# A change to a kernel

A Trainium2 kernel in raw Bass. Each change is traced through the code before it is run; then its result is given, and at the end why.

## The inputs

From the reference program:

~~~python
kernel_name = 'mk_seq_preln_d1_jaxref_r4_9e2440'
~~~

The reference program's inputs, by name, type and shape:

~~~text
L0_attn_x: float32 [2, 1024, 512]
L0_attn_wq: float32 [512, 512]
L0_attn_wk: float32 [512, 128]
L0_attn_wv: float32 [512, 128]
L0_attn_wo: float32 [512, 512]
L0_ffn_gate_W_packed: int32 [4096, 256]
L0_ffn_gate_scales: float32 [4096, 16]
L0_ffn_up_W_packed: int32 [4096, 256]
L0_ffn_up_scales: float32 [4096, 16]
L0_ffn_down_W_packed: int32 [512, 2048]
L0_ffn_down_scales: float32 [512, 128]
~~~

## The kernel

This version passes the check below. Parts that the changes do not touch are left out, as marked.

~~~python
from contextlib import ExitStack
import concourse.bass as bass
import numpy as np
from concourse import mybir
F32 = mybir.dt.float32
F32R = mybir.dt.float32r
BF16 = mybir.dt.bfloat16
FP8 = mybir.dt.float8e5
I32 = mybir.dt.int32
U32 = mybir.dt.uint32
ALU = mybir.AluOpType
ACT = mybir.ActivationFunctionType
AX_X = mybir.AxisListType.X
P = 128
B, T, D = 2, 1024, 512
HEADS, KV_HEADS, HD = 16, 4, 32
REP = HEADS // KV_HEADS
KV = KV_HEADS * HD
MLP, QBLOCK = 4096, 32
TILES = B * T // P
QT_TILES = T // P
DC = D // P
BANK = 512
EPS = 1e-5
MASKED = -1e30
GELU_C, GELU_A = 0.7978845608028654, 0.044715
GROUP = 2 * P
GROUPS = MLP // GROUP
CHUNKS = B * T // BANK
WORDS = D // 2 * GROUP // P
CODE_SCALE = float(2 ** 14)
class Slots:
    def __init__(self, count, period, first, lag):
        self.count, self.period, self.first, self.lag = count, period, first, lag
    def run(self, eng, emit):
        loops = (self.count - self.first) // self.period
        for j in range(self.first):
            emit(0, j)
        with eng.Fori(0, loops) as k:
            for j in range(self.first, self.first + self.period):
                emit(k, j)
        for j in range(self.first, self.count + self.lag - loops * self.period):
            emit(loops, j)
    def live(self, k, j):
        return not isinstance(k, int) or 0 <= self.period * k + j < self.count
def wait(eng, sem, value):
    if not isinstance(value, int) or value > 0:
        eng.wait_ge(sem, value)
def block_kernel(nc, x_in, wq_in, wk_in, wv_in, wo_in, rope_in, codes_in, scales_in, out):
    with ExitStack() as ctx:
        def sem(name):
            return ctx.enter_context(nc.semaphore(name))
        def in_scope(scope):
            return lambda name, cols, dt=F32: scope.enter_context(nc.sbuf_tensor(name, [P, cols], dt))
        sb = in_scope(ctx)
        x_res = sb("x_res", TILES * D)
        ident = sb("ident", P)
        ident_bf = sb("ident_bf", P, BF16)
        causal = sb("causal", P, BF16)
        stats = sb("stats", 2 * 6)
# ... lines 61 to 67 left out
        neg_max = sb("neg_max", 4)
        row_sum = sb("row_sum", 2 * REP)
        inv_sum = sb("inv_sum", REP)
        with ExitStack() as scope_c:
            sb = in_scope(scope_c)
            q_nat = sb("q_nat", KV_HEADS * TILES * P)
# ... lines 74 to 76 left out
            with ExitStack() as scope_ab:
                sb = in_scope(scope_ab)
                v_nat = sb("v_nat", KV_HEADS * TILES * HD)
                k_stack = sb("k_stack", KV_HEADS * TILES * P, F32R)
                with ExitStack() as scope_a:
                    sb = in_scope(scope_a)
                    W = D + 2 * KV
# ... lines 84 to 94 left out
                probs = [sb(f"probs{r}", T) for r in range(4)]
                probs_t = [sb(f"probs_t{r}", BANK) for r in range(4)]
                q_parts = [sb(f"q_parts{r}", REP * 4 * HD, F32R) for r in range(2)]
                q_stack = [sb(f"q_stack{r}", REP * P, F32R) for r in range(2)]
# ... lines 99 to 110 left out
        sb = in_scope(ctx)
# ... lines 112 to 116 left out
        psum = ctx.enter_context(nc.psum_tensor("psum", [P, 8 * BANK], F32))
        def bank(n, cols=BANK, at=0):
            return psum[:, n * BANK + at:n * BANK + at + cols]
        x_in_dma = [sem("x_in_dma0"), sem("x_in_dma1")]
        w_dma, rope_dma, wo_dma = sem("w_dma"), sem("rope_dma"), sem("wo_dma")
        consts = sem("consts")
# ... lines 123 to 126 left out
        a_qkv_ps, a_qkv_sb, a_rope, a_rotated, a_k_hi, a_k_parts, a_kt_ps, a_kt_sb = (sem("a_" + n) for n in (
            "qkv_ps", "qkv_sb", "rope", "rotated", "k_hi", "k_parts", "kt_ps", "kt_sb"))
        b_q_hi, b_q_parts, b_qt_ps, b_qt_sb = sem("b_q_hi"), sem("b_q_parts"), sem("b_qt_ps"), sem("b_qt_sb")
        b_scores, b_max, b_exp, b_pt_ps, b_pt_act, b_pt_dve, b_pv, b_inv, b_out = (sem("b_" + n) for n in (
            "scores", "max", "exp", "pt_ps", "pt_act", "pt_dve", "pv", "inv", "out"))
# ... lines 132 to 142 left out
        def wait_apart(eng, sem, value):
            wait(eng, sem, value)
            if not isinstance(value, int):
                eng.sem_inc(passed[eng.engine])
        def f32(ap):
            return ap.bitcast(F32)
        def by_g(ap, cols):
            return ap.rearrange("p (g c) -> p g c", g=KV_HEADS, c=cols)
        A = Slots(TILES, period=4, first=6, lag=4)
        def x_tile(t):
            return x_res[:, bass.ds(t * D, D)]
        PAIR_STEPS = QT_TILES * REP
        BS = Slots(KV_HEADS * B * PAIR_STEPS, period=PAIR_STEPS, first=8, lag=4)
        def step(k, j):
            s = j % PAIR_STEPS
            return k + j // PAIR_STEPS, s // REP, s % REP, PAIR_STEPS * k + j
        def n_parts(i):
            return -(-(i + 1) // 4)
        PAIR_PARTS = REP * sum(n_parts(i) for i in range(QT_TILES))
        def part(k, j, c=0):
            s = j % PAIR_STEPS
            before = sum(n_parts(r // REP) for r in range(s)) + c
            return PAIR_PARTS * (k + j // PAIR_STEPS) + before, before
        def evacuated(eng, k, j, c, ago):
            n, r = part(k, j, c)
            half = PAIR_PARTS // 2 * (k + j // PAIR_STEPS) + (r - ago) // 2 + 1
            wait(eng, b_pt_dve if (r - ago) % 2 else b_pt_act, half)
        C = Slots(TILES, period=2, first=6, lag=4)
        GROUP_ITEMS = CHUNKS * 2
        DS = Slots(GROUPS * GROUP_ITEMS, period=2 * GROUP_ITEMS, first=GROUP_ITEMS, lag=2)
        PIECE_AT = {2: 0, 4: 1, 6: 2}
        def piece(k, j):
            if j % GROUP_ITEMS in PIECE_AT and DS.live(k, j + GROUP_ITEMS):
                m = PIECE_AT[j % GROUP_ITEMS]
                g = j // GROUP_ITEMS + 1
                return m, g % 2, 6 * k + 3 * g + m
            return None
        def columns(buf, m):
            return buf[:, m * 2 * WORDS:(m + 1) * 2 * WORDS]
        block = ctx.enter_context(nc.Block())
        @block.sync
        def _(sp):
            for u in range(TILES // 2):
                wait(sp, x_in_dma[u % 2], 16 * (u // 2))
                sp.dma_start(x_res[:, u * 2 * D:(u + 1) * 2 * D].rearrange("p (n d) -> p n d", n=2),
                             x_in[u * 2 * P:(u + 1) * 2 * P, :].rearrange("(n p) d -> p n d", p=P)
                             ).then_inc(x_in_dma[u % 2], 16)
            sp.wait_ge(a_kt_sb, TILES)
            sp.wait_ge(a_k_parts, TILES)
            sp.dma_start(wo_raw[:].rearrange("p (c n) -> p c n", c=DC),
                         wo_in.rearrange("(c p) n -> p c n", p=P)).then_inc(wo_dma, 16)
            sp.wait_ge(b_out, KV_HEADS * TILES)
            sp.wait_ge(wo_lo_done, 1)
            def load_group(g):
                sp.dma_start(codes[:], codes_in[bass.ds(g, 1), :, :].rearrange("g p w -> (g p) w")
                             ).then_inc(codes_dma, 16)
                sp.dma_start(scales[:], scales_in[bass.ds(g, 1), :, :].rearrange("g s w -> (g s) w").unsqueeze(1)
                             .broadcast_to([P // 16, 16, 3 * WORDS])).then_inc(scales_dma, 16)
            load_group(0)
            with sp.Fori(1, GROUPS) as g:
                sp.wait_ge(d_w, g * 3)
                load_group(g)
            for j in range(CHUNKS):
                sp.wait_ge(d_acc, 4 * ((GROUPS - 1) * CHUNKS + j + 1))
                sp.dma_start(out[j * BANK:(j + 1) * BANK, :].rearrange("(n p) d -> p n d", p=P),
                             x_res[:, j * 4 * D:(j + 1) * 4 * D].rearrange("p (n d) -> p n d", n=4)
                             ).then_inc(out_dma, 16)
            sp.wait_ge(out_dma, 16 * CHUNKS)
        @block.gpsimd
        def _(pool):
            passed[pool.engine] = waits_of_pool
            pool.memset(minus_half[:], -0.5).then_inc(consts, 1)
            pool.memset(ident[:], 0.0).then_inc(consts, 1)
            pool.memset(ident_bf[:], 0.0).then_inc(consts, 1)
            pool.memset(causal[:], 0.0).then_inc(consts, 1)
            pool.wait_ge(consts, 4)
            for m in (ident, ident_bf):
                pool.affine_select(out=m[:], in_=m[:], compare_op=ALU.not_equal, fill=1.0, base=0,
                                   pattern=[[-1, P]], channel_multiplier=1).then_inc(consts, 1)
            pool.affine_select(out=causal[:], in_=causal[:], compare_op=ALU.is_ge, fill=MASKED, base=0,
                               pattern=[[-1, P]], channel_multiplier=1).then_inc(consts, 1)
            def inverse_deviation(t, r, mean_sem, veps_sem, rstd_sem):
                wait_apart(pool, mean_sem, t + 1)
                pool.tensor_scalar(var_eps[:, r:r + 1], mean_var[:, 2 * r + 1:2 * r + 2], EPS, None,
                                   ALU.add).then_inc(veps_sem, 1)
                pool.wait_ge(veps_sem, t + 1)
                pool.tensor_tensor(rstd[:, r:r + 1], var_eps[:, r:r + 1], minus_half[:],
                                   ALU.pow).then_inc(rstd_sem, 1)
            def slot_a(k, j):
# ... lines 232 to 234 left out
                if A.live(k, j - 3):
                    t, r = t - 3, (j - 3) % 2
                    wait_apart(pool, a_rope, t + 1)
                    wait_apart(pool, a_k_hi, t - 1)
# ... lines 239 to 251 left out
                    parts = k_parts[r][:].rearrange("p (g s d) -> p g s d", g=KV_HEADS, s=4)
                    twice = k_nat[r][:].rearrange("p (g d) -> p g d", d=HD).unsqueeze(2).broadcast_to(
                        [P, KV_HEADS, 2, HD])
                    pool.tensor_copy(parts[:, :, 0:2, :], twice).then_inc(a_k_hi, 1)
                    pool.wait_ge(a_k_hi, t + 1)
                    pool.tensor_tensor(parts[:, :, 2:4, :], twice, f32(parts[:, :, 0:2, :]),
                                       ALU.subtract).then_inc(a_k_parts, 1)
            A.run(pool, slot_a)
            pool.wait_ge(a_kt_sb, TILES)
            units = Slots(KV_HEADS * TILES, period=2, first=2, lag=0)
            def unit(k, j):
                u, r = 2 * k + j, j % 2
                wait_apart(pool, b_qt_ps, u - 1)
                parts = q_parts[r][:].rearrange("p (h a s d) -> p h a s d", h=REP, a=2, s=2)
                twice = q_nat[:, bass.ds(u * P, P)].rearrange("p (h d) -> p h d", h=REP).unsqueeze(2).broadcast_to(
                    [P, REP, 2, HD])
                pool.tensor_copy(parts[:, :, :, 0, :], twice).then_inc(b_q_hi, 1)
                wait_apart(pool, b_q_hi, u + 1)
                pool.tensor_tensor(parts[:, :, :, 1, :], twice, f32(parts[:, :, :, 0, :]),
                                   ALU.subtract).then_inc(b_q_parts, 1)
            units.run(pool, unit)
            pool.wait_ge(b_out, KV_HEADS * TILES)
            def weights_low(m, buf, n):
                pool.wait_ge(d_w_hi, n + 1)
                pool.tensor_tensor(columns(wg_lo[buf], m), w_full[:], f32(columns(wg_hi[buf], m)),
                                   ALU.subtract).then_inc(d_w_lo, 1)
# ... lines 278 to 289 left out
            def slot_d(k, j):
                s = DS.period * k + j
                if p := piece(k, j):
                    weights_low(*p)
                if DS.live(k, j):
                    pool.wait_ge(d_y_hi, s + 1)
                    pool.tensor_tensor(act_lo[j % 4][:], y_buf[j % 2][:], f32(act_hi[j % 4][:]),
                                       ALU.subtract).then_inc(d_y_lo, 1)
            DS.run(pool, slot_d)
        @block.scalar
        def _(act):
# ... lines 301 to 328 left out
            act.wait_ge(wo_dma, 16)
            act.activation(wo_hi[:], wo_raw[:], ACT.Copy).then_inc(wo_hi_done, 1)
            def queries_out(r, u):
                act.wait_ge(b_qt_ps, u + 1)
                wait(act, b_scores, REP * (u - 1))
                act.activation(q_stack[r][:], bank(7), ACT.Copy).then_inc(b_qt_sb, 1)
            queries_out(0, 0)
            def slot_b(k, j):
                if BS.live(k, j):
                    _, i, h, s = step(k, j)
                    keys = (i + 1) * P
                    u = QT_TILES * k + j // REP
                    act.wait_ge(b_max, s + 1)
                    if not isinstance(k, int) or s >= 4:
                        wait(act, b_pt_ps, part(k, j - 3)[0])
                    if h == 0:
                        wait(act, b_out, u - 1)
                    act.activation(probs[j % 4][:, 0:keys], psum[:, j % 2 * 2 * BANK:j % 2 * 2 * BANK + keys], ACT.Exp,
                                   bias=neg_max[:, j % 4:j % 4 + 1],
                                   accum_out=row_sum[:, (i % 2) * REP + h:(i % 2) * REP + h + 1]).then_inc(b_exp, 1)
                if BS.live(k, j - 2):
                    _, i, h, s = step(k, j - 2)
                    for c in range(n_parts(i)):
                        n, r = part(k, j - 2, c)
                        if r % 2 == 0:
                            cols = min(i + 1 - 4 * c, 4) * P
                            act.wait_ge(b_pt_ps, n + 1)
                            wait(act, b_pv, n - 3)
                            act.activation(probs_t[r % 4][:, 0:cols], bank(4, cols), ACT.Copy).then_inc(b_pt_act, 1)
                if j % REP == 1 and BS.live(k, j + 3):
                    queries_out((j + 3) // REP % 2, QT_TILES * k + (j + 3) // REP)
            BS.run(act, slot_b)
            def weights_high(m, buf, n):
                act.wait_ge(d_w, n + 1)
                act.activation(columns(wg_hi[buf], m), w_full[:], ACT.Copy).then_inc(d_w_hi, 1)
# ... lines 364 to 396 left out
        def _(dve):
            passed[dve.engine] = waits_of_dve
            def moments(t, r, r4, stats_sem, mean_sem):
                st = stats[:, 6 * r:6 * r + 6]
                dve.bn_stats(st, x_tile(t)).then_inc(stats_sem, 1)
                wait_apart(dve, stats_sem, t + 1)
                dve.bn_aggr(mean_var[:, 2 * r4:2 * r4 + 2], st).then_inc(mean_sem, 1)
            def normalise(t, r, r4, xn_sem):
                dve.tensor_scalar(xn[r][:], x_tile(t), mean_var[:, 2 * r4:2 * r4 + 1], rstd[:, r4:r4 + 1],
                                  ALU.subtract, ALU.mult).then_inc(xn_sem, 1)
# ... lines 407 to 436 left out
            dve.wait_ge(wo_hi_done, 1)
            dve.tensor_tensor(wo_lo[:], wo_raw[:], f32(wo_hi[:]), ALU.subtract).then_inc(wo_lo_done, 1)
            def slot_b(k, j):
                if BS.live(k, j):
                    _, i, h, s = step(k, j)
                    dve.wait_ge(b_scores, s + 1)
                    dve.tensor_reduce(neg_max[:, j % 4:j % 4 + 1],
                                      psum[:, j % 2 * 2 * BANK:j % 2 * 2 * BANK + (i + 1) * P],
                                      axis=AX_X, op=ALU.max, negate=True).then_inc(b_max, 1)
                if BS.live(k, j - 2):
                    _, i, h, s = step(k, j - 2)
                    for c in range(n_parts(i)):
                        n, r = part(k, j - 2, c)
                        if r % 2 == 1:
                            cols = min(i + 1 - 4 * c, 4) * P
                            dve.wait_ge(b_pt_ps, n + 1)
                            wait(dve, b_pv, n - 3)
                            dve.tensor_copy(probs_t[r % 4][:, 0:cols], bank(5, cols)).then_inc(b_pt_dve, 1)
                if j % REP == 3 and BS.live(k, j - 4):
                    _, i, h, s = step(k, j - 4)
                    u = QT_TILES * k + (j - 4) // REP
                    dve.wait_ge(b_pv, part(k, j - 3)[0])
                    dve.reciprocal(inv_sum[:], row_sum[:, (i % 2) * REP:(i % 2 + 1) * REP]).then_inc(b_inv, 1)
                    dve.wait_ge(b_inv, u + 1)
                    dve.tensor_tensor(q_nat[:, bass.ds(u * P, P)].rearrange("p (h d) -> p h d", d=HD),
                                      bank(6, P).rearrange("p (h d) -> p h d", d=HD),
                                      inv_sum[:].unsqueeze(2).broadcast_to([P, REP, HD]), ALU.mult
                                      ).then_inc(b_out, 1)
            BS.run(dve, slot_b)
            def unpack(m, n, group_count):
                if m == 0:
                    dve.wait_ge(codes_dma, group_count)
                    dve.wait_ge(scales_dma, group_count)
                words = codes[:, m * WORDS:(m + 1) * WORDS].bitcast(U32)
                dve.tensor_scalar(bits_a[:], words, 12, 0xF0000, ALU.logical_shift_left,
                                  ALU.bitwise_and).then_inc(d_bits, 1)
                dve.wait_ge(d_bits, 4 * n + 1)
                dve.scalar_tensor_tensor(bits_b[:], words, 0xF, bits_a[:], ALU.bitwise_and,
                                         ALU.bitwise_or).then_inc(d_bits, 1)
                dve.wait_ge(d_bits, 4 * n + 2)
                dve.scalar_tensor_tensor(bits_a[:], bits_b[:], 3, bits_b[:], ALU.logical_shift_left,
                                         ALU.bitwise_or).then_inc(d_bits, 1)
                dve.wait_ge(d_bits, 4 * n + 3)
                dve.tensor_scalar(bits_b[:], bits_a[:], 1, 0x008E008E, ALU.logical_shift_left,
                                  ALU.bitwise_and).then_inc(d_bits, 1)
                wait_apart(dve, d_bits, 4 * n + 4)
                wait_apart(dve, d_w_lo, n)
                value = bits_b[:].bitcast(FP8).rearrange("p (w b) -> p b w", b=4)
                for nibble in range(2):
                    last = dve.scalar_tensor_tensor(w_full[:, nibble * WORDS:(nibble + 1) * WORDS],
                                                    value[:, 2 * nibble, :], CODE_SCALE,
                                                    scales[:, m * WORDS:(m + 1) * WORDS], ALU.mult, ALU.mult)
                last.then_inc(d_w, 1)
# ... lines 490 to 536 left out
        def _(pe):
            pe.wait_ge(consts, 7)
            pe.wait_ge(w_lo_done, 1)
            def split_product(dst, lhs, rhs, first=True, last=True, n=DC):
                for c in range(n):
                    for q, (a, b) in enumerate(((0, 0), (0, 1), (1, 0))):
                        mm = pe.matmul(dst, lhs(a, c), rhs(b, c), start=first and c == 0 and q == 0,
                                       stop=last and c == n - 1 and q == 2)
                return mm
# ... lines 546 to 571 left out
            A.run(pe, slot_a)
            pe.wait_ge(a_kt_sb, TILES)
            def queries(r, u):
                pe.wait_ge(b_q_parts, u + 1)
                wait(pe, b_qt_sb, u)
                for h in range(REP):
                    tr = pe.transpose(bank(7, P, h * P), f32(q_parts[r][:, h * P:(h + 1) * P]), ident[:])
                tr.then_inc(b_qt_ps, 1)
            queries(0, 0)
            def slot_b(k, j):
                if BS.live(k, j):
                    pair, i, h, s = step(k, j)
                    keys = (i + 1) * P
                    if h == 0:
                        pe.wait_ge(b_qt_sb, QT_TILES * k + j // REP + 1)
                    wait(pe, b_exp, s - 1)
                    lhs = q_stack[i % 2][:, h * P:(h + 1) * P]
                    for at in range(0, keys, BANK):
                        n = min(keys - at, BANK)
                        diagonal = at + n == keys
                        pe.matmul(bank(j % 2 * 2 + at // BANK, n), lhs,
                                  k_stack[:, bass.ds(pair * T + at, n)], start=True, stop=not diagonal)
                        if diagonal:
                            mm = pe.matmul(bank(j % 2 * 2 + at // BANK, P, n - P), ident_bf[:], causal[:],
                                           start=False, stop=True)
                    mm.then_inc(b_scores, 1)
                if j % REP == 1 and BS.live(k, j + 3):
                    queries((j + 3) // REP % 2, QT_TILES * k + (j + 3) // REP)
                if BS.live(k, j - 2):
                    pair, i, h, s = step(k, j - 2)
                    pe.wait_ge(b_exp, s + 1)
                    for c in range(n_parts(i)):
                        n, r = part(k, j - 2, c)
                        evacuated(pe, k, j - 2, c, 2)
                        for kb in range(4 * c, min(4 * c + 4, i + 1)):
                            tr = pe.transpose(bank(4 + r % 2, P, kb % 4 * P),
                                              probs[(j - 2) % 4][:, kb * P:(kb + 1) * P], ident[:])
                        tr.then_inc(b_pt_ps, 1)
                if BS.live(k, j - 3):
                    pair, i, h, s = step(k, j - 3)
                    if h == 0:
                        wait(pe, b_out, QT_TILES * k + (j - 3) // REP)
                    for c in range(n_parts(i)):
                        n, r = part(k, j - 3, c)
                        evacuated(pe, k, j - 3, c, 0)
                        for kb in range(4 * c, min(4 * c + 4, i + 1)):
                            mm = pe.matmul(bank(6, HD, h * HD), probs_t[r % 4][:, kb % 4 * P:(kb % 4 + 1) * P],
                                           v_nat[:, bass.ds(pair * QT_TILES * HD + kb * HD, HD)],
                                           start=h == 0 and kb == 0, stop=h == REP - 1 and kb == i,
                                           skip_group_check=True)
                        mm.then_inc(b_pv, 1)
# ... lines 623 to 684 left out
def rope_tables():
    freqs = (1.0 / np.float32(10000.0) ** (np.arange(0, HD, 2, dtype=np.float32) / np.float32(HD))).astype(np.float32)
    angle = np.arange(T, dtype=np.float32)[:, None] * freqs[None, :]
    cos, sin = np.cos(angle), np.sin(angle)
    q = np.concatenate([cos, cos, sin, -sin], axis=1)
    return np.concatenate([q, q / np.float32(np.sqrt(HD))], axis=1).astype(np.float32)
def kernel(**inputs):
# ... lines 692 to 694 left out
    pair, blocks = P, GROUP // QBLOCK
# ... lines 696 to 710 left out
    args = [nc.dram_tensor(f"in_{n}", v.shape, mybir.dt.from_np(v.dtype), kind="ExternalInput").ap()
            for n, v in arrays.items()]
    out = nc.dram_tensor("out", (B * T, D), F32, kind="ExternalOutput").ap()
# ... lines 714 to 717 left out
~~~

## The check

Each version is built for the chip and then run in the instruction-level simulator with its race detector on. The run must end, and the outputs must be finite and agree with the reference within bounds. A version can fail by a data race, a semaphore race, a deadlock, NaN or inf, wrong values, a read of memory that it has not written, or a refusal by the build. The simulator fills memory that was never written with NaN and refuses most reads of bytes that still belong to an earlier tile.

## Change 1, to the kernel above

~~~diff
--- before.py
+++ after.py
@@ -23,6 +23,7 @@
 BANK = 512
 EPS = 1e-5
 MASKED = -1e30
+VW = 2 * HD + 1
 GELU_C, GELU_A = 0.7978845608028654, 0.044715
 GROUP = 2 * P
 GROUPS = MLP // GROUP
@@ -57,6 +58,7 @@
         ident = sb("ident", P)
         ident_bf = sb("ident_bf", P, BF16)
         causal = sb("causal", P, BF16)
+        causal_t = sb("causal_t", BANK, BF16)
         stats = sb("stats", 2 * 6)
         mean_var = sb("mean_var", 4 * 2)
         var_eps = sb("var_eps", 4)
@@ -65,9 +67,10 @@
         xn = [sb(f"xn{r}", D) for r in range(2)]
         lhs_hi = [sb(f"lhs_hi{r}", D, F32R) for r in range(2)]
         lhs_lo = [sb(f"lhs_lo{r}", D, F32R) for r in range(2)]
-        neg_max = sb("neg_max", 4)
-        row_sum = sb("row_sum", 2 * REP)
-        inv_sum = sb("inv_sum", REP)
+        neg_part = [sb(f"neg_part{r}", REP * 2) for r in range(2)]
+        neg_max = sb("neg_max", REP)
+        max_parts = [sb(f"max_parts{r}", REP * 2, F32R) for r in range(2)]
+        inv_sum = [sb(f"inv_sum{r}", REP) for r in range(2)]
         with ExitStack() as scope_c:
             sb = in_scope(scope_c)
             q_nat = sb("q_nat", KV_HEADS * TILES * P)
@@ -92,10 +95,16 @@
                     k_parts = [sb(f"k_parts{r}", 4 * KV, F32R) for r in range(2)]
                 sb = in_scope(scope_ab)
                 wo_raw = sb("wo_raw", DC * D)
-                probs = [sb(f"probs{r}", T) for r in range(4)]
-                probs_t = [sb(f"probs_t{r}", BANK) for r in range(4)]
+                k_blocks = sb("k_blocks", T, F32R)
+                v_blocks = sb("v_blocks", QT_TILES * VW, F32R)
+                probs = [sb(f"probs{r}", BANK) for r in range(4)]
+                probs_hi = [sb(f"probs_hi{r}", BANK, F32R) for r in range(4)]
+                probs_lo = [sb(f"probs_lo{r}", BANK, F32R) for r in range(4)]
+                out_t = [sb(f"out_t{r}", BANK) for r in range(2)]
+                part_hi = [sb(f"part_hi{r}", P) for r in range(2)]
+                part_lo = [sb(f"part_lo{r}", P) for r in range(2)]
                 q_parts = [sb(f"q_parts{r}", REP * 4 * HD, F32R) for r in range(2)]
-                q_stack = [sb(f"q_stack{r}", REP * P, F32R) for r in range(2)]
+                q_stack = [sb(f"q_stack{r}", REP * P, F32R) for r in range(4)]
             with ExitStack() as scope_d:
                 sb = in_scope(scope_d)
                 xt_hi = sb("xt_hi", DC * B * T, F32R)
@@ -127,8 +136,14 @@
         a_qkv_ps, a_qkv_sb, a_rope, a_rotated, a_k_hi, a_k_parts, a_kt_ps, a_kt_sb = (sem("a_" + n) for n in (
             "qkv_ps", "qkv_sb", "rope", "rotated", "k_hi", "k_parts", "kt_ps", "kt_sb"))
         b_q_hi, b_q_parts, b_qt_ps, b_qt_sb = sem("b_q_hi"), sem("b_q_parts"), sem("b_qt_ps"), sem("b_qt_sb")
-        b_scores, b_max, b_exp, b_pt_ps, b_pt_act, b_pt_dve, b_pv, b_inv, b_out = (sem("b_" + n) for n in (
-            "scores", "max", "exp", "pt_ps", "pt_act", "pt_dve", "pv", "inv", "out"))
+        b_by_query, b_part_max, b_max, b_max_hi, b_max_parts, b_mt_ps, b_mt_sb = (sem("b_" + n) for n in (
+            "by_query", "part_max", "max", "max_hi", "max_parts", "mt_ps", "mt_sb"))
+        b_by_key, b_exp, b_pv = sem("b_by_key"), sem("b_exp"), sem("b_pv")
+        b_hi = [sem("b_hi_even"), sem("b_hi_odd")]
+        b_lo = [sem("b_lo_even"), sem("b_lo_odd")]
+        b_k_block, b_v_hi, b_v_block = sem("b_k_block"), sem("b_v_hi"), sem("b_v_block")
+        b_out_sb, b_out_ps, b_inv, b_scaled, b_out = (sem("b_" + n) for n in (
+            "out_sb", "out_ps", "inv", "scaled", "out"))
         c_attn, c_at_ps, c_at_hi, c_at_lo, c_proj, c_x, c_stats, c_mean, c_veps, c_rstd, c_xn, c_xt_ps, c_xt_hi, \
             c_xt_lo = (sem("c_" + n) for n in ("attn", "at_ps", "at_hi", "at_lo", "proj", "x", "stats", "mean",
                                                "veps", "rstd", "xn", "xt_ps", "xt_hi", "xt_lo"))
@@ -151,22 +166,31 @@
         A = Slots(TILES, period=4, first=6, lag=4)
         def x_tile(t):
             return x_res[:, bass.ds(t * D, D)]
-        PAIR_STEPS = QT_TILES * REP
-        BS = Slots(KV_HEADS * B * PAIR_STEPS, period=PAIR_STEPS, first=8, lag=4)
-        def step(k, j):
-            s = j % PAIR_STEPS
-            return k + j // PAIR_STEPS, s // REP, s % REP, PAIR_STEPS * k + j
+        PAIR_CHUNKS = QT_TILES * (QT_TILES + 1) // 2
+        UNITS = KV_HEADS * B * QT_TILES
+        BS = Slots(KV_HEADS * B * PAIR_CHUNKS, period=PAIR_CHUNKS, first=10, lag=7)
+        FIRST_CHUNK = [i * (i + 1) // 2 for i in range(QT_TILES + 1)]
+        def chunk(k, j):
+            c = j % PAIR_CHUNKS
+            i = max(i for i in range(QT_TILES) if FIRST_CHUNK[i] <= c)
+            pair = k + j // PAIR_CHUNKS
+            return pair, i, c - FIRST_CHUNK[i], QT_TILES * pair + i, PAIR_CHUNKS * k + j
+        def unit_ahead(pair, i, ahead):
+            pair, i = pair + (i + ahead) // QT_TILES, (i + ahead) % QT_TILES
+            u = QT_TILES * pair + i
+            return None if isinstance(u, int) and u >= UNITS else (pair, i, u)
         def n_parts(i):
-            return -(-(i + 1) // 4)
-        PAIR_PARTS = REP * sum(n_parts(i) for i in range(QT_TILES))
-        def part(k, j, c=0):
-            s = j % PAIR_STEPS
-            before = sum(n_parts(r // REP) for r in range(s)) + c
-            return PAIR_PARTS * (k + j // PAIR_STEPS) + before, before
-        def evacuated(eng, k, j, c, ago):
-            n, r = part(k, j, c)
-            half = PAIR_PARTS // 2 * (k + j // PAIR_STEPS) + (r - ago) // 2 + 1
-            wait(eng, b_pt_dve if (r - ago) % 2 else b_pt_act, half)
+            return -(-(i + 1) * P // BANK)
+        PARTS_BEFORE = [REP * sum(n_parts(a) for a in range(i)) for i in range(QT_TILES + 1)]
+        def parts(pair, i):
+            at = [(h, c) for h in range(REP) for c in range(n_parts(i))]
+            return [(PARTS_BEFORE[-1] * pair + PARTS_BEFORE[i] + n, n % 2, h, c, c * BANK,
+                     min((i + 1) * P - c * BANK, BANK)) for n, (h, c) in enumerate(at)]
+        def parts_ahead(pair, i, kb):
+            if not (unit := unit_ahead(pair, i, 2)):
+                return None, []
+            p = parts(*unit[:2])
+            return unit, p[len(p) * kb // (i + 1):len(p) * (kb + 1) // (i + 1)]
         C = Slots(TILES, period=2, first=6, lag=4)
         GROUP_ITEMS = CHUNKS * 2
         DS = Slots(GROUPS * GROUP_ITEMS, period=2 * GROUP_ITEMS, first=GROUP_ITEMS, lag=2)
@@ -179,6 +203,9 @@
             return None
         def columns(buf, m):
             return buf[:, m * 2 * WORDS:(m + 1) * 2 * WORDS]
+        CONSTS_A = 13
+        def half_count(k, j):
+            return PAIR_CHUNKS // 2 * k + j // 2 + 1
         block = ctx.enter_context(nc.Block())
         @block.sync
         def _(sp):
@@ -215,12 +242,21 @@
             pool.memset(ident[:], 0.0).then_inc(consts, 1)
             pool.memset(ident_bf[:], 0.0).then_inc(consts, 1)
             pool.memset(causal[:], 0.0).then_inc(consts, 1)
-            pool.wait_ge(consts, 4)
+            pool.memset(causal_t[:], 0.0).then_inc(consts, 1)
+            for r in range(2):
+                first = by_g(k_parts[r][:], P)[:, :, 0:HD]
+                pool.memset(f32(first), 0.0).then_inc(consts, 1)
+            pool.wait_ge(consts, 7)
+            for r in range(2):
+                pool.memset(f32(by_g(k_parts[r][:], P)[:, :, 0:2]), 1.0).then_inc(consts, 1)
             for m in (ident, ident_bf):
                 pool.affine_select(out=m[:], in_=m[:], compare_op=ALU.not_equal, fill=1.0, base=0,
                                    pattern=[[-1, P]], channel_multiplier=1).then_inc(consts, 1)
             pool.affine_select(out=causal[:], in_=causal[:], compare_op=ALU.is_ge, fill=MASKED, base=0,
                                pattern=[[-1, P]], channel_multiplier=1).then_inc(consts, 1)
+            causal_t3 = causal_t[:].rearrange("p (h q) -> p h q", h=REP)
+            pool.affine_select(out=causal_t3, in_=causal_t3, compare_op=ALU.is_ge, fill=MASKED, base=0,
+                               pattern=[[0, REP], [1, P]], channel_multiplier=-1).then_inc(consts, 1)
             def inverse_deviation(t, r, mean_sem, veps_sem, rstd_sem):
                 wait_apart(pool, mean_sem, t + 1)
                 pool.tensor_scalar(var_eps[:, r:r + 1], mean_var[:, 2 * r + 1:2 * r + 2], EPS, None,
@@ -235,7 +271,7 @@
                 if A.live(k, j - 3):
                     t, r = t - 3, (j - 3) % 2
                     wait_apart(pool, a_rope, t + 1)
-                    wait_apart(pool, a_k_hi, t - 1)
+                    wait_apart(pool, a_k_parts, t - 1)
                     cos, sin = (s[r][:].rearrange("p (h a d) -> p h a d", a=2, d=HD // 2) for s in (by_cos, by_sin))
                     q_out = q_nat[:].rearrange("p (g c) -> p g c", g=KV_HEADS)[:, :, bass.ds(t * P, P)]
                     k_out = k_nat[r][:].rearrange("p (h a d) -> p h a d", a=2, d=HD // 2)
@@ -249,27 +285,69 @@
                     rot.then_inc(a_rotated, 1)
                     wait_apart(pool, a_rotated, t + 1)
                     wait_apart(pool, a_kt_ps, t - 1)
-                    parts = k_parts[r][:].rearrange("p (g s d) -> p g s d", g=KV_HEADS, s=4)
+                    slots = k_parts[r][:].rearrange("p (g s d) -> p g s d", g=KV_HEADS, s=4)
+                    k_in = k_nat[r][:].rearrange("p (g d) -> p g d", d=HD)
                     twice = k_nat[r][:].rearrange("p (g d) -> p g d", d=HD).unsqueeze(2).broadcast_to(
                         [P, KV_HEADS, 2, HD])
-                    pool.tensor_copy(parts[:, :, 0:2, :], twice).then_inc(a_k_hi, 1)
+                    pool.tensor_copy(slots[:, :, 1:3, :], twice).then_inc(a_k_hi, 1)
                     pool.wait_ge(a_k_hi, t + 1)
-                    pool.tensor_tensor(parts[:, :, 2:4, :], twice, f32(parts[:, :, 0:2, :]),
+                    pool.tensor_tensor(slots[:, :, 3, :], k_in, f32(slots[:, :, 1, :]),
                                        ALU.subtract).then_inc(a_k_parts, 1)
             A.run(pool, slot_a)
             pool.wait_ge(a_kt_sb, TILES)
-            units = Slots(KV_HEADS * TILES, period=2, first=2, lag=0)
-            def unit(k, j):
-                u, r = 2 * k + j, j % 2
+            for r in range(2):
+                pool.memset(f32(q_parts[r][:].rearrange("p (h c) -> p h c", h=REP)[:, :, 0:HD]), 0.0).then_inc(consts, 1)
+            v_ones = v_blocks[:].rearrange("p (b c) -> p b c", b=QT_TILES)[:, :, VW - 1:VW]
+            pool.memset(f32(v_ones), 1.0).then_inc(consts, 1)
+            pool.wait_ge(consts, CONSTS_A + 3)
+            def query_parts(pair, i, u):
                 wait_apart(pool, b_qt_ps, u - 1)
-                parts = q_parts[r][:].rearrange("p (h a s d) -> p h a s d", h=REP, a=2, s=2)
-                twice = q_nat[:, bass.ds(u * P, P)].rearrange("p (h d) -> p h d", h=REP).unsqueeze(2).broadcast_to(
-                    [P, REP, 2, HD])
-                pool.tensor_copy(parts[:, :, :, 0, :], twice).then_inc(b_q_hi, 1)
+                slots = q_parts[i % 2][:].rearrange("p (h s d) -> p h s d", h=REP, s=4)
+                q_in = q_nat[:, bass.ds(u * P, P)].rearrange("p (h d) -> p h d", h=REP)
+                pool.tensor_copy(slots[:, :, 1::2, :], q_in.unsqueeze(2).broadcast_to([P, REP, 2, HD])
+                                 ).then_inc(b_q_hi, 1)
                 wait_apart(pool, b_q_hi, u + 1)
-                pool.tensor_tensor(parts[:, :, :, 1, :], twice, f32(parts[:, :, :, 0, :]),
+                pool.tensor_tensor(slots[:, :, 2, :], q_in, f32(slots[:, :, 1, :]),
                                    ALU.subtract).then_inc(b_q_parts, 1)
-            units.run(pool, unit)
+            def pair_block(pair, kb):
+                n = QT_TILES * pair + kb
+                pool.tensor_copy(k_blocks[:, kb * P:(kb + 1) * P], k_stack[:, bass.ds(pair * T + kb * P, P)]
+                                 ).then_inc(b_k_block, 1)
+                v_in = v_nat[:, bass.ds(pair * QT_TILES * HD + kb * HD, HD)]
+                v_hi = v_blocks[:, kb * VW:kb * VW + HD]
+                pool.tensor_copy(v_hi, v_in).then_inc(b_v_hi, 1)
+                wait_apart(pool, b_v_hi, n + 1)
+                pool.tensor_tensor(v_blocks[:, kb * VW + HD:kb * VW + 2 * HD], v_in, f32(v_hi),
+                                   ALU.subtract).then_inc(b_v_block, 1)
+            for i in range(2):
+                query_parts(0, i, i)
+            for kb in range(QT_TILES):
+                pair_block(0, kb)
+            for i in range(2, 4):
+                query_parts(0, i, i)
+            def slot_b(k, j):
+                if BS.live(k, j):
+                    pair, i, kb, u, n = chunk(k, j)
+                    if kb == 0 and (unit := unit_ahead(pair, i, 4)):
+                        query_parts(*unit)
+                if BS.live(k, j - 1) and j % 2 == 1:
+                    r = (j - 1) % 4
+                    n = PAIR_CHUNKS * k + j - 1
+                    pool.wait_ge(b_hi[0], half_count(k, j - 1))
+                    pool.tensor_tensor(probs_lo[r][:], probs[r][:], f32(probs_hi[r][:]),
+                                       ALU.subtract).then_inc(b_lo[0], 1)
+                if BS.live(k, j - 4):
+                    pair, i, kb, u, n = chunk(k, j - 4)
+                    if i == QT_TILES - 1 and unit_ahead(pair, i, 1):
+                        wait_apart(pool, b_pv, n + 1)
+                        pair_block(pair + 1, kb)
+                if BS.live(k, j - 7):
+                    pair, i, kb, u, n = chunk(k, j - 7)
+                    if kb == i:
+                        wait_apart(pool, b_scaled, u + 1)
+                        pool.tensor_tensor(q_nat[:, bass.ds(u * P, P)], part_hi[i % 2][:], part_lo[i % 2][:],
+                                           ALU.add).then_inc(b_out, 1)
+            BS.run(pool, slot_b)
             pool.wait_ge(b_out, KV_HEADS * TILES)
             def weights_low(m, buf, n):
                 pool.wait_ge(d_w_hi, n + 1)
@@ -328,35 +406,36 @@
             A.run(act, slot_a)
             act.wait_ge(wo_dma, 16)
             act.activation(wo_hi[:], wo_raw[:], ACT.Copy).then_inc(wo_hi_done, 1)
-            def queries_out(r, u):
+            def queries_out(pair, i, u):
                 act.wait_ge(b_qt_ps, u + 1)
-                wait(act, b_scores, REP * (u - 1))
-                act.activation(q_stack[r][:], bank(7), ACT.Copy).then_inc(b_qt_sb, 1)
-            queries_out(0, 0)
+                wait(act, b_by_key, PAIR_CHUNKS * (pair - (i < 4)) + FIRST_CHUNK[(i - 4) % 8 + 1])
+                act.activation(q_stack[i % 4][:], bank(5), ACT.Copy).then_inc(b_qt_sb, 1)
+            def maxima_out(pair, i, u):
+                act.wait_ge(b_mt_ps, u + 1)
+                act.activation(q_stack[i % 4][0:2, :], psum[0:2, 5 * BANK:6 * BANK], ACT.Copy).then_inc(b_mt_sb, 1)
+            for i in range(3):
+                queries_out(0, i, i)
+            maxima_out(0, 0, 0)
             def slot_b(k, j):
                 if BS.live(k, j):
-                    _, i, h, s = step(k, j)
-                    keys = (i + 1) * P
-                    u = QT_TILES * k + j // REP
-                    act.wait_ge(b_max, s + 1)
-                    if not isinstance(k, int) or s >= 4:
-                        wait(act, b_pt_ps, part(k, j - 3)[0])
-                    if h == 0:
-                        wait(act, b_out, u - 1)
-                    act.activation(probs[j % 4][:, 0:keys], psum[:, j % 2 * 2 * BANK:j % 2 * 2 * BANK + keys], ACT.Exp,
-                                   bias=neg_max[:, j % 4:j % 4 + 1],
-                                   accum_out=row_sum[:, (i % 2) * REP + h:(i % 2) * REP + h + 1]).then_inc(b_exp, 1)
-                if BS.live(k, j - 2):
-                    _, i, h, s = step(k, j - 2)
-                    for c in range(n_parts(i)):
-                        n, r = part(k, j - 2, c)
-                        if r % 2 == 0:
-                            cols = min(i + 1 - 4 * c, 4) * P
-                            act.wait_ge(b_pt_ps, n + 1)
-                            wait(act, b_pv, n - 3)
-                            act.activation(probs_t[r % 4][:, 0:cols], bank(4, cols), ACT.Copy).then_inc(b_pt_act, 1)
-                if j % REP == 1 and BS.live(k, j + 3):
-                    queries_out((j + 3) // REP % 2, QT_TILES * k + (j + 3) // REP)
+                    pair, i, kb, u, n = chunk(k, j)
+                    act.wait_ge(b_by_key, n + 1)
+                    wait(act, b_pv, n - 3)
+                    act.activation(probs[j % 4][:], bank(2 + j % 2), ACT.Exp).then_inc(b_exp, 1)
+                    if kb == 0 and (unit := unit_ahead(pair, i, 1)):
+                        maxima_out(*unit)
+                    if j % 2 == 0:
+                        act.wait_ge(b_exp, n + 1)
+                        act.activation(probs_hi[j % 4][:], probs[j % 4][:], ACT.Copy).then_inc(b_hi[0], 1)
+                    if kb == i and (unit := unit_ahead(pair, i, 3)):
+                        queries_out(*unit)
+                if BS.live(k, j - 4):
+                    pair, i, kb, u, n = chunk(k, j - 4)
+                    if kb == i:
+                        act.wait_ge(b_pv, n + 1)
+                        wait(act, b_out_ps, u - 1)
+                        act.activation(out_t[i % 2][0:VW, :], bank(4 + 3 * (i % 2))[0:VW, :],
+                                       ACT.Copy).then_inc(b_out_sb, 1)
             BS.run(act, slot_b)
             def weights_high(m, buf, n):
                 act.wait_ge(d_w, n + 1)
@@ -436,32 +515,51 @@
             A.run(dve, slot_a)
             dve.wait_ge(wo_hi_done, 1)
             dve.tensor_tensor(wo_lo[:], wo_raw[:], f32(wo_hi[:]), ALU.subtract).then_inc(wo_lo_done, 1)
+            def part_maxima(pair, i, u, pieces):
+                for n, r, h, c, at, keys in pieces:
+                    dve.wait_ge(b_by_query, n + 1)
+                    dve.tensor_reduce(neg_part[i % 2][:, 2 * h + c:2 * h + c + 1], bank(r, keys), axis=AX_X,
+                                      op=ALU.max, negate=True).then_inc(b_part_max, 1)
+                if pieces and pieces[-1][2] == REP - 1 and pieces[-1][3] == n_parts(i) - 1:
+                    dve.wait_ge(b_part_max, pieces[-1][0] + 1)
+                    each = neg_part[i % 2][:].rearrange("p (h c) -> p h c", h=REP)[:, :, 0:n_parts(i)]
+                    dve.tensor_reduce(neg_max[:], each, axis=AX_X, op=ALU.min).then_inc(b_max, 1)
+                    dve.wait_ge(b_max, u + 1)
+                    wait(dve, b_mt_ps, u - 1)
+                    both = max_parts[i % 2][:].rearrange("p (h s) -> p h s", h=REP)
+                    dve.tensor_copy(both[:, :, 0], neg_max[:]).then_inc(b_max_hi, 1)
+                    dve.wait_ge(b_max_hi, u + 1)
+                    dve.tensor_tensor(both[:, :, 1], neg_max[:], f32(both[:, :, 0]),
+                                      ALU.subtract).then_inc(b_max_parts, 1)
+            for i in range(2):
+                part_maxima(0, i, i, parts(0, i))
             def slot_b(k, j):
                 if BS.live(k, j):
-                    _, i, h, s = step(k, j)
-                    dve.wait_ge(b_scores, s + 1)
-                    dve.tensor_reduce(neg_max[:, j % 4:j % 4 + 1],
-                                      psum[:, j % 2 * 2 * BANK:j % 2 * 2 * BANK + (i + 1) * P],
-                                      axis=AX_X, op=ALU.max, negate=True).then_inc(b_max, 1)
-                if BS.live(k, j - 2):
-                    _, i, h, s = step(k, j - 2)
-                    for c in range(n_parts(i)):
-                        n, r = part(k, j - 2, c)
-                        if r % 2 == 1:
-                            cols = min(i + 1 - 4 * c, 4) * P
-                            dve.wait_ge(b_pt_ps, n + 1)
-                            wait(dve, b_pv, n - 3)
-                            dve.tensor_copy(probs_t[r % 4][:, 0:cols], bank(5, cols)).then_inc(b_pt_dve, 1)
-                if j % REP == 3 and BS.live(k, j - 4):
-                    _, i, h, s = step(k, j - 4)
-                    u = QT_TILES * k + (j - 4) // REP
-                    dve.wait_ge(b_pv, part(k, j - 3)[0])
-                    dve.reciprocal(inv_sum[:], row_sum[:, (i % 2) * REP:(i % 2 + 1) * REP]).then_inc(b_inv, 1)
-                    dve.wait_ge(b_inv, u + 1)
-                    dve.tensor_tensor(q_nat[:, bass.ds(u * P, P)].rearrange("p (h d) -> p h d", d=HD),
-                                      bank(6, P).rearrange("p (h d) -> p h d", d=HD),
-                                      inv_sum[:].unsqueeze(2).broadcast_to([P, REP, HD]), ALU.mult
-                                      ).then_inc(b_out, 1)
+                    pair, i, kb, u, n = chunk(k, j)
+                    unit, pieces = parts_ahead(pair, i, kb)
+                    if unit:
+                        part_maxima(*unit, pieces)
+                if BS.live(k, j - 1) and j % 2 == 0:
+                    r = (j - 1) % 4
+                    dve.wait_ge(b_exp, PAIR_CHUNKS * k + j)
+                    dve.tensor_copy(probs_hi[r][:], probs[r][:]).then_inc(b_hi[1], 1)
+                    dve.wait_ge(b_hi[1], half_count(k, j - 1))
+                    dve.tensor_tensor(probs_lo[r][:], probs[r][:], f32(probs_hi[r][:]),
+                                      ALU.subtract).then_inc(b_lo[1], 1)
+                if BS.live(k, j - 6):
+                    pair, i, kb, u, n = chunk(k, j - 6)
+                    if kb == i:
+                        out3 = bank(6, REP * VW).rearrange("p (h c) -> p h c", h=REP)
+                        inv = inv_sum[i % 2]
+                        dve.wait_ge(b_out_ps, u + 1)
+                        dve.reciprocal(inv[:], out3[:, :, VW - 1]).then_inc(b_inv, 1)
+                        dve.wait_ge(b_inv, u + 1)
+                        wait(dve, b_out, u - 1)
+                        inv3 = inv[:].unsqueeze(2).broadcast_to([P, REP, HD])
+                        for dst, at in ((part_hi, 0), (part_lo, HD)):
+                            last = dve.tensor_tensor(dst[i % 2][:].rearrange("p (h d) -> p h d", h=REP),
+                                                     out3[:, :, at:at + HD], inv3, ALU.mult)
+                        last.then_inc(b_scaled, 1)
             BS.run(dve, slot_b)
             def unpack(m, n, group_count):
                 if m == 0:
@@ -535,7 +633,7 @@
             DS.run(dve, slot_d)
         @block.tensor
         def _(pe):
-            pe.wait_ge(consts, 7)
+            pe.wait_ge(consts, CONSTS_A)
             pe.wait_ge(w_lo_done, 1)
             def split_product(dst, lhs, rhs, first=True, last=True, n=DC):
                 for c in range(n):
@@ -571,55 +669,82 @@
                     tr.then_inc(a_kt_ps, 1)
             A.run(pe, slot_a)
             pe.wait_ge(a_kt_sb, TILES)
-            def queries(r, u):
+            def queries(pair, i, u):
                 pe.wait_ge(b_q_parts, u + 1)
                 wait(pe, b_qt_sb, u)
+                wait(pe, b_mt_sb, 0 if isinstance(u, int) and u < 3 else u - 1)
                 for h in range(REP):
-                    tr = pe.transpose(bank(7, P, h * P), f32(q_parts[r][:, h * P:(h + 1) * P]), ident[:])
+                    tr = pe.transpose(bank(5, P, h * P), f32(q_parts[i % 2][:, h * P:(h + 1) * P]), ident[:])
                 tr.then_inc(b_qt_ps, 1)
-            queries(0, 0)
+            def maxima(pair, i, u):
+                pe.wait_ge(b_max_parts, u + 1)
+                if isinstance(u, int):
+                    pe.wait_ge(b_qt_sb, min(max(u + 2, 3), UNITS))
+                else:
+                    pe.wait_ge(b_qt_sb, u + 2)
+                for h in range(REP):
+                    tr = pe.transpose(psum[0:2, 5 * BANK + h * P:5 * BANK + (h + 1) * P],
+                                      f32(max_parts[i % 2][:, 2 * h:2 * h + 2]), ident[:])
+                tr.then_inc(b_mt_ps, 1)
+            def scores_by_query(pair, i, u, pieces):
+                for n, r, h, c, at, keys in pieces:
+                    if n is pieces[0][0]:
+                        pe.wait_ge(b_qt_sb, u + 1)
+                    wait(pe, b_part_max, n - 1)
+                    diagonal = at + keys == (i + 1) * P
+                    mm = pe.matmul(bank(r, keys), q_stack[i % 4][:, h * P:(h + 1) * P],
+                                   k_stack[:, bass.ds(pair * T + at, keys)], start=True, stop=not diagonal)
+                    if diagonal:
+                        mm = pe.matmul(bank(r, P, keys - P), ident_bf[:], causal[:], start=False, stop=True)
+                    mm.then_inc(b_by_query, 1)
+            for i in range(3):
+                queries(0, i, i)
+            for i in range(2):
+                scores_by_query(0, i, i, parts(0, i))
+            maxima(0, 0, 0)
             def slot_b(k, j):
                 if BS.live(k, j):
-                    pair, i, h, s = step(k, j)
-                    keys = (i + 1) * P
-                    if h == 0:
-                        pe.wait_ge(b_qt_sb, QT_TILES * k + j // REP + 1)
-                    wait(pe, b_exp, s - 1)
-                    lhs = q_stack[i % 2][:, h * P:(h + 1) * P]
-                    for at in range(0, keys, BANK):
-                        n = min(keys - at, BANK)
-                        diagonal = at + n == keys
-                        pe.matmul(bank(j % 2 * 2 + at // BANK, n), lhs,
-                                  k_stack[:, bass.ds(pair * T + at, n)], start=True, stop=not diagonal)
-                        if diagonal:
-                            mm = pe.matmul(bank(j % 2 * 2 + at // BANK, P, n - P), ident_bf[:], causal[:],
-                                           start=False, stop=True)
-                    mm.then_inc(b_scores, 1)
-                if j % REP == 1 and BS.live(k, j + 3):
-                    queries((j + 3) // REP % 2, QT_TILES * k + (j + 3) // REP)
-                if BS.live(k, j - 2):
-                    pair, i, h, s = step(k, j - 2)
-                    pe.wait_ge(b_exp, s + 1)
-                    for c in range(n_parts(i)):
-                        n, r = part(k, j - 2, c)
-                        evacuated(pe, k, j - 2, c, 2)
-                        for kb in range(4 * c, min(4 * c + 4, i + 1)):
-                            tr = pe.transpose(bank(4 + r % 2, P, kb % 4 * P),
-                                              probs[(j - 2) % 4][:, kb * P:(kb + 1) * P], ident[:])
-                        tr.then_inc(b_pt_ps, 1)
+                    pair, i, kb, u, n = chunk(k, j)
+                    if kb == 0:
+                        pe.wait_ge(b_mt_sb, u + 1)
+                    if kb == i:
+                        pe.wait_ge(b_k_block, QT_TILES * pair + kb + 1)
+                    wait(pe, b_exp, n - 1)
+                    mm = pe.matmul(bank(2 + j % 2), k_blocks[:, kb * P:(kb + 1) * P], q_stack[i % 4][:],
+                                   start=True, stop=kb != i)
+                    if kb == i:
+                        mm = pe.matmul(bank(2 + j % 2), ident_bf[:], causal_t[:], start=False, stop=True)
+                    mm.then_inc(b_by_key, 1)
+                    unit, pieces = parts_ahead(pair, i, kb)
+                    if unit:
+                        scores_by_query(*unit, pieces)
                 if BS.live(k, j - 3):
-                    pair, i, h, s = step(k, j - 3)
-                    if h == 0:
-                        wait(pe, b_out, QT_TILES * k + (j - 3) // REP)
-                    for c in range(n_parts(i)):
-                        n, r = part(k, j - 3, c)
-                        evacuated(pe, k, j - 3, c, 0)
-                        for kb in range(4 * c, min(4 * c + 4, i + 1)):
-                            mm = pe.matmul(bank(6, HD, h * HD), probs_t[r % 4][:, kb % 4 * P:(kb % 4 + 1) * P],
-                                           v_nat[:, bass.ds(pair * QT_TILES * HD + kb * HD, HD)],
-                                           start=h == 0 and kb == 0, stop=h == REP - 1 and kb == i,
-                                           skip_group_check=True)
-                        mm.then_inc(b_pv, 1)
+                    pair, i, kb, u, n = chunk(k, j - 3)
+                    if kb == 0:
+                        wait(pe, b_out_sb, u - 1)
+                    if kb == i:
+                        pe.wait_ge(b_v_block, QT_TILES * pair + kb + 1)
+                    r = (j - 3) % 4
+                    pe.wait_ge(b_lo[r % 2], half_count(k, j - 3))
+                    for q, part in enumerate((probs_hi, probs_lo)):
+                        mm = pe.matmul(bank(4 + 3 * (i % 2))[0:VW, :], v_blocks[:, kb * VW:(kb + 1) * VW], part[r][:],
+                                       start=kb == 0 and q == 0, stop=kb == i and q == 1)
+                    mm.then_inc(b_pv, 1)
+                if BS.live(k, j):
+                    pair, i, kb, u, n = chunk(k, j)
+                    if kb == 0 and (unit := unit_ahead(pair, i, 1)):
+                        maxima(*unit)
+                    if kb == i and (unit := unit_ahead(pair, i, 3)):
+                        queries(*unit)
+                if BS.live(k, j - 5):
+                    pair, i, kb, u, n = chunk(k, j - 5)
+                    if kb == i:
+                        pe.wait_ge(b_out_sb, u + 1)
+                        wait(pe, b_scaled, u)
+                        for h in range(REP):
+                            tr = pe.transpose(bank(6, VW, h * VW), out_t[i % 2][0:VW, h * P:(h + 1) * P],
+                                              ident[0:VW, 0:VW])
+                        tr.then_inc(b_out_ps, 1)
             BS.run(pe, slot_b)
             pe.wait_ge(wo_lo_done, 1)
             pe.wait_ge(b_out, KV_HEADS * TILES)
~~~

### Trace

1. Hunks in order.
 - Constants: `VW = 65`.
 - SBUF: new `causal_t`, `neg_part`, `max_parts`, two `inv_sum`, `k_blocks`, `v_blocks`, `probs_hi/lo`, `out_t`, `part_hi/lo`, four `q_stack`.
 - Semaphores: the B set is replaced, with `b_hi` and `b_lo` split by parity.
 - Helpers: `BS` now counts key chunks (period 36, first 10, lag 7); `parts` and `unit_ahead` are new.
 - Pool: constants, a new k slot layout, `query_parts`, `pair_block`, low halves of even chunks, final add.
 - ACT: `queries_out`, `maxima_out`, exp, even high halves, `out_t`.
 - DVE: maxima, odd high and low halves, scaling.
 - PE: scores both ways, PV, transposes; banks 0-1 by query, 2-3 by key, 4/7 PV, 5 queries and maxima, 6 output.

2. Constants. Five memsets plus two on `k_parts` make 7, matching `pool.wait_ge(consts, 7)`. Two ones-memsets, two identities, `causal` and `causal_t` bring 13 = `CONSTS_A`. Two `q_parts` memsets and `v_ones` make 16 = `CONSTS_A + 3`. Increments 14-16 follow `a_kt_sb`, which needs PE past its own wait, so the 13 cannot be met by others.

3. Algebra. k slots are (ones in rows 0:2, hi, hi, lo). q slots are (0, hi, lo, hi), since `1::2` is 1 and 3. The product is hi·hi + lo·hi + hi·lo. While rows 0:2 of `q_stack` are zero the by-query score is plain; after `maxima_out` they hold the two parts of -max, so the by-key score has the maximum subtracted. `causal_t` keeps q - key >= 0. Row 64 of the PV output is the sum. `neg_max` is the min of negated maxima, which is right.

4. Space. The B part of `scope_ab` is 8192+4096+2080+24576+4096+2048+4096+8192 = 57376 bytes, against 40960 before. With `x_res`, `q_nat`, `k_stack`, `v_nat` and the normalisation buffers the visible sum is about 178 KB of about 213 KB. Declarations in the omitted lines prevent a full total, but one or two 8 KB weight buffers still fit.

5. Loop bounds. Count 288, loops (288-10)//36 = 7, tail j = 10..42 at k = 7. The largest tail slot serves j-7 = 35, the last chunk. In the loop k = 6, j = 45 gives pair 7, i = 3; four ahead is i = 7, unit 63, still valid. Period 36 keeps j%4 and j%2, and eight units per pair keep i%2 and i%4.

6. Does bank 5 collide? PE order is q0 q1 q2 m0, then m(v+1), q(v+3) per unit v. m(v+1) needs q(v+2) copied: `b_qt_sb >= u + 2` is v+3. m0 uses max(2,3)=3. q(v+3) needs m(v+1) copied: `b_mt_sb >= u - 1` is v+2. At the end m63 directly follows m62; unit 62's first chunk has already waited `b_mt_sb >= 63`. The bank is ordered in all cases.

7. `q_stack[i % 4]` rewritten too early? For pair 1, i = 0 the wait is 36*0 + FIRST_CHUNK[5] = 15, all chunks of units 0-4 of pair 0; unit 4 is the previous owner. For i = 3 of pair 0 it is -36+36 = 0, no wait, first use. Rows 0:2 are changed after `b_mt_ps`, which follows `b_max_parts`, hence every by-query product.

8. By-query banks: `wait(pe, b_part_max, n - 1)` frees the bank of n-2. Each unit has 4 or 8 parts, so local n%2 agrees with global parity. `n is pieces[0][0]` compares the same object and holds for the first piece. `max_parts[i%2]` waits `b_mt_ps >= u-1`. `neg_max` is rewritten after the previous unit's subtraction on the in-order VectorE, with completion waits on later reductions in between.

9. Chunk pipeline. By-key n waits `b_exp >= n-1`; exp n waits `b_pv >= n-3`, freeing `probs`, `probs_hi`, `probs_lo` of n-4. Even n: ACT waits its own `b_exp`, copies high; Pool waits `b_hi[0] >= 18k + (j-1)//2 + 1`. Odd n: DVE waits `b_exp`, then `b_hi[1]`. The ScalarE and VectorE read-after-write cases have waits, which the Trainium skill's VectorE page demands even on one engine. PE waits on the right `b_lo` parity.

10. Could the next pair's blocks overwrite live ones? `pair_block(pair + 1, kb)` runs after `b_pv >= n + 1` for chunk (7, kb), the last reader of both blocks. Chunk (pair+1, i) first reads block i after `b_k_block >= 8*(pair+1)+i+1`, and smaller kb were awaited by earlier units. Block 0 is made in Pool slot 32, needed in slot 36; block 7 in slot 39 needs only PE slot 38. The ones column is untouched.

11. Output. PV alternates banks 4 and 7 with `b_out_sb >= u-1`. `out_t` waits `b_out_ps >= u-1`; bank 6 waits `b_scaled >= u`; `part_hi/lo` wait `b_out >= u-1`. Bank 6 takes 4*65 = 260 columns, inside 512. Pool reads only SBUF, as the PSUM page of the Trainium skill requires. Each narrow write to PSUM is absent: all are fp32. The matmul of 65 rows with start clears its bank's bits and no other group shares that bank.

12. Deadlock? A unit ending at chunk c goes: PE PV slot c+3, ACT c+4, PE c+5, DVE c+6, Pool c+7. The closest reuse is i = 1 after i = 7 two units back (38 against 35): DVE slot 44 needs Pool slot 42, PE slot 40 needs ACT slot 39. Slot 0: PE does by-key 0, scores of unit 2, maxima 1, queries 3; ACT does exp 0, maxima 1, high copy, queries 3. The same order holds, and PE's unit 1 maxima come from DVE's prologue. Pool's `query_parts(2)` needs only queries 0. No cycle appears.

13. Phase borders. Pool's first B memsets follow `a_kt_sb`; PE enters B behind the same wait and leaves behind `b_out` 64, as do Pool and sync. `q_nat` for u is rewritten long after its queries were split. Changed `a_k_parts >= t-1` covers the subtraction that reads `k_nat`. The bodies of slot_c and parts of slot_a are left out and are not guessed at.

14. Weighing. No printed line yields a fault. The riskiest access is `pair_block` overwriting `k_blocks` and `v_blocks` while PE pipelines, closed by `wait_apart(pool, b_pv, n + 1)`. Residual risk lies in builder checks of the fp32-view memset under an F32R operand and in omitted phase C lines that now see `b_out` from Pool. The forecast is a pass.

Verdict before the run: it passes the check (chance of passing: 82 in 100).

### Result

The version passed the check.

## Why change 1 passed

A near version failed with a data race:

~~~text
PsumBankConflict: PSUM bank conflict (core 0): Activation READ(psum) and the earlier PE WRITE(psum) both use PSUM bank 5, partitions 0-31, and nothing orders them: the earlier instruction is PE instruction #562 and engine Activation is only synchronized with PE instructions through #558.
Prior Instruction I-4755 :  PE Matmult out=[dt.float32@psum_set+2944:[[4096, 128], [1, 128]]] in=[dt.float32@ident_set:[[128, 128], [1, 128]], dt.float32@q_parts1_set+384:[[512, 128], [1, 128]]] start_tensor_calc=True stop_tensor_calc=True is_transpose=True tile_size=(128, 128) tile_position=(0, 0)  update:S[b_qt_ps]++1
[cut]
~~~

From that version to this one:

~~~diff
--- before.py
+++ after.py
@@ -673,5 +673,5 @@
                 pe.wait_ge(b_q_parts, u + 1)
                 wait(pe, b_qt_sb, u)
-                wait(pe, b_mt_sb, u - 2)
+                wait(pe, b_mt_sb, 0 if isinstance(u, int) and u < 3 else u - 1)
                 for h in range(REP):
                     tr = pe.transpose(bank(5, P, h * P), f32(q_parts[i % 2][:, h * P:(h + 1) * P]), ident[:])
@@ -679,5 +679,8 @@
             def maxima(pair, i, u):
                 pe.wait_ge(b_max_parts, u + 1)
-                wait(pe, b_qt_sb, 3 if isinstance(u, int) and u == 0 else u + 2)
+                if isinstance(u, int):
+                    pe.wait_ge(b_qt_sb, min(max(u + 2, 3), UNITS))
+                else:
+                    pe.wait_ge(b_qt_sb, u + 2)
                 for h in range(REP):
                     tr = pe.transpose(psum[0:2, 5 * BANK + h * P:5 * BANK + (h + 1) * P],
~~~

PSUM bank 5 is the tightest place: it carries each unit's transposed queries and, in partitions 0 and 1, each unit's transposed maxima. Inside `slot_b` PE issues `maxima` for unit v+1, then `queries` for unit v+3. So `queries` of unit u may write only once ACT has copied the maxima of unit u-2, the (u-1)th increment of `b_mt_sb`. The passing line waits for exactly that, `u - 1`, and uses 0 for u < 3. Those three calls precede every `maxima`, and u = 2 would otherwise wait for a count of 1, which ACT gives only after a `maxima` that comes later on PE's queue.

The near version had `wait(pe, b_mt_sb, u - 2)`, one too low. Its message shows a PE transpose from `q_parts1` into bank 5, the fourth head by its offset 384, with Activation synchronized only through #558 while the write is #562. The message does not print the reader; likely it is `maxima_out` of unit 1 against `queries` of unit 3 in slot 0. There the old wait asks for 1, which the copy of unit 0 meets, and the new one asks for 2. The second hunk plays no part in this message: it changes only the wait of `maxima` for unit 63, where `u + 2` is 65 while `b_qt_sb` ends at 64, a count that could never be met.

The rule comes from the message and the Trainium skill's PSUM page: two engines on one bank and quadrant must be ordered. Chip behaviour was not run.

The trace in hindsight. The forecast was right. Step 6 decided it: it derived that `queries` of v+3 needs the maxima of v+1 copied and matched this to "`b_mt_sb >= u - 1` is v+2", the count the near version missed by one. Step 12 has one false statement: "The closest reuse is i = 1 after i = 7 two units back". Bank 6 is reused after one unit: i = 0 ends at chunk 36 after i = 7 at 35, so PE slot 41 waits for `b_scaled` from DVE slot 41. No cycle follows, since PE issues that slot's by-query products before this wait. The pass settles step 4's open space total and step 14's doubts about the fp32-view memsets and the left-out phase C lines, for this check only. Step 14 named `pair_block` as riskiest, though bank 5 was the place that broke nearby.

To carry over. When two kinds of transposes share one PSUM bank with different look-aheads, list the writers in issue order and check that each waits for the evacuation of its immediate predecessor. Recount that semaphore value separately for the prologue, where the alternation has not begun.
